# A change to a kernel

A Trainium2 kernel in raw Bass. Each change is traced through the code before it is run; then its result is given, and at the end why.

## The inputs

From the reference program:

~~~python
kernel_name = 'mk_decoder_preln_d2_seqx_r4_845cf4'
~~~

The reference program's inputs, by name, type and shape:

~~~text
x: float32 [8, 112, 512]
ctx_512: float32 [8, 375, 128]
L0_attn_Wq: float32 [512, 2048]
L0_attn_bq: float32 [2048]
L0_attn_Wk: float32 [512, 512]
L0_attn_bk: float32 [512]
L0_attn_Wv: float32 [512, 512]
L0_attn_bv: float32 [512]
L0_attn_Wo: float32 [2048, 512]
L0_attn_bo: float32 [512]
L0_attn_sinks: float32 [32]
L0_xattn_Wq: float32 [2048, 512]
L0_xattn_w_kc_q: float32 [16, 128, 384]
L0_xattn_w_kc_kv: float32 [16, 128, 128]
L0_xattn_W_qr: float32 [16, 384, 64]
L0_xattn_W_kr: float32 [16, 128, 64]
L0_xattn_Wo: float32 [512, 2048]
L0_ffn_w_fc: float32 [2048, 512]
L0_ffn_w_proj: float32 [512, 2048]
L1_attn_Wq: float32 [2048, 512]
L1_attn_Wk: float32 [512, 512]
L1_attn_Wv: float32 [512, 512]
L1_attn_Wo: float32 [512, 2048]
L1_xattn_Wq: float32 [512, 512]
L1_xattn_Wkv_expand: float32 [1024, 128]
L1_xattn_Wout: float32 [512, 512]
L1_ffn_Wg: float32 [2, 512, 8]
L1_ffn_bg: float32 [2, 8]
L1_ffn_Wup: float32 [6, 512, 256]
L1_ffn_bup: float32 [6, 256]
L1_ffn_Wsw: float32 [6, 256, 256]
L1_ffn_bsw: float32 [6, 256]
L1_ffn_Wdn: float32 [6, 256, 512]
L1_ffn_bdn: float32 [6, 512]
L1_ffn_Wsu: float32 [512, 512]
L1_ffn_bsu: float32 [512]
L1_ffn_Wsa: float32 [256, 256]
L1_ffn_bsa: float32 [256]
L1_ffn_Wsd: float32 [512, 512]
L1_ffn_bsd: float32 [512]
~~~

## The kernel

This version passes the check below. Parts that the changes do not touch are left out, as marked.

~~~python
from contextlib import ExitStack
from itertools import islice
import numpy as np
import concourse.bass as bass
from concourse import mybir
F = mybir.dt.float32
R = mybir.dt.float32r
A = mybir.AluOpType
ACT = mybir.ActivationFunctionType
AX = mybir.AxisListType
NB, S, D, L = 8, 112, 512, 375
LP = 384
# ... lines 13 to 54 left out
def build(nc, g):
# ... lines 56 to 63 left out
    with ExitStack() as ctx:
# ... lines 65 to 866 left out
                                last.then_inc(*done("pe_q", "k", hp, half, e_))
                    if hp == 7 and half == 0:
                        e.wait_ge(*upon("act_q", "C", 7))
                        x_scores(e, 0)
        def act_q(e):
            for st in range(2, 10):
                if st < 8:
                    key_hi(e, st)
                    key_query_out(e, st)
                if st == 9:
                    e.activation(expo[:, :], C("ones")[:, 0:1], ACT.Exp)
                if st > 1:
                    hp = st - 2
                    for half in range(2):
                        if hp:
                            e.wait_ge(*upon("pe_q", "k", hp - 1, half, 1))
                        e.wait_ge(*upon("pe_q", "q", hp, half))
                        e.activation(qrh[half][:, 0, :], PS[:, 3 + half, 0:HT], ACT.Copy).then_inc(*done("act_q", "qr", hp, half))
                if st <= 8:
                    token_query_hi(e, st - 1)
                if st > 1:
                    hp = st - 2
                    for half in range(2):
                        h = 2 * hp + 1
                        e.wait_ge(*upon("pe_q", "k", hp, half, 1))
                        e.activation(qx_at(half, h), psv(kbank(half, 1, hp)), ACT.Copy).then_inc(*done("act_q", "o", hp, half))
        def dve_q(e):
            for st in range(2, 10):
                if st < 8:
                    key_lo(e, st)
                if st > 1:
                    hp = st - 2
                    for half in range(2):
                        e.wait_ge(*upon("act_q", "qr", hp, half))
                        e.tensor_tensor(qrh[half][:, 1, :], PS[:, 3 + half, 0:HT], qrh[half][:, 0, :].bitcast(F),
                                        A.subtract).then_inc(*done("dve_q", "qr", hp, half))
                if st <= 8:
                    token_query_lo(e, st - 1)
                if st > 1:
                    hp = st - 2
                    for half in range(2):
                        if hp == 7 and half:
                            x_largest(e, 0)
                        h = 2 * hp
                        e.wait_ge(*upon("pe_q", "k", hp, half, 0))
                        e.tensor_copy(qx_at(half, h), psv(kbank(half, 0, hp))).then_inc(*done("dve_q", "o", hp, half))
                for b in range(NB)[st - 2 + (st > 4):st - 1 + (st > 3)]:
                    rotate_columns(e, b)
        def pool_q(e):
            e.wait_ge(*upon("sp_ct", 1))
            e.wait_ge(*upon("sp_ck", 1))
            for b in range(NB):
                rotate_rows(e, b)
            for i in range(2):
                e.tensor_scalar(kxh[i][:, L:L + 1], C("ones")[:, 0:1], 0.0, None, A.mult)
                last = e.tensor_scalar(kxl[i][:, L:L + 1], C("ones")[:, 0:1], 0.0, None, A.mult)
            last.then_inc(*done("pool_x", "pad"))
            keys_parts(e, 0)
            query_parts(e, 0, 0)
        UX = 64
        def keys_parts(e, b):
            e.wait_ge(*upon("dve_ctx", "k", b if b == 0 else NB - 1))
            if b > 1:
                e.wait_ge(*upon("pe_x", "sc", 8 * b - 9))
            e.tensor_copy(kxh[b % 2][:, 0:L], kvT[:, b, :]).then_inc(*done("pool_x", "kh", b))
            e.wait_ge(*upon("pool_x", "kh", b))
            e.tensor_tensor(kxl[b % 2][:, 0:L], kvT[:, b, :], kxh[b % 2][:, 0:L].bitcast(F), A.subtract).then_inc(*done("pool_x", "k", b))
        def tiles(u):
            return range(2 * (u % 4), min(2 * (u % 4) + 2, 7))
        def slot_of(s):
            return QO[:, 8 * (s % 2) + s // 2, :, :].rearrange("p h s -> p (h s)")
        def query_parts(e, s, i):
            q = slot_of(s)[:, (0, 512)[i]:(512, 896)[i]]
            if s < 2 or s == 8:
                hp, half = (2 + i, 0) if s == 0 else (6 + i, 0) if s == 1 else (7, 1)
                e.wait_ge(*upon("dve_q", "o", hp, half))
                e.wait_ge(*upon("act_q", "o", hp, half))
            if s:
                e.wait_ge(*upon("pe_x", "sc", 4 * s - 3 + 2 * i))
            e.tensor_copy(qxh[i][:, :], q).then_inc(*done("pool_x", "qh", s, i))
# ... lines 947 to 958 stand in the diff
                    e.wait_ge(*upon("dve_x", "rx", u))
                    x_share(e, u).then_inc(*done("pool_x", "p", u))
                if st == 6:
                    rest_w(e, piece["ox", 0][0])
            for i in range(1, 3):
                rest_w(e, piece["ox", i][0])
        def x_share(e, u):
            k, n = u % 4, len(tiles(u))
            return e.tensor_tensor(Sx[k][:, 0:n, 0:L], Sx[k][:, 0:n, 0:L], rx[:, k, 0:n].unsqueeze(2).to_broadcast([P, n, L]), A.mult)
        def x_scores(e, u):
            b, bank, i = u // 8, 2 * (u % 2), u % 4 // 2
            if u % 8 == 0:
                e.wait_ge(*upon("pool_x", "k", b))
            e.wait_ge(*upon("pool_x", "q", u // 4, i))
            if u > 1:
                e.wait_ge(*upon("act_x", "exp", u - 2))
            for t in tiles(u):
                o = t % 4 * 128
                last = mm3(e, PS[:, bank + t % 2, 0:L + 1], qxh[i][:, o:o + 128], qxl[i][:, o:o + 128], kxh[b % 2][:, :],
                           kxl[b % 2][:, :], True, True)
            last.then_inc(*done("pe_x", "sc", u))
        def x_largest(e, u):
            bank, n = 2 * (u % 2), len(tiles(u))
            e.wait_ge(*upon("pe_x", "sc", u))
            e.tensor_reduce(nm[:, u % 4, 0:n], PS[:, bank:bank + n, 0:L], AX.X, A.max, negate=True).then_inc(*done("dve_x", "nm", u))
        def x_values(e, s, j0, j1):
            b = s // 2
            if j0 == 0:
                e.wait_ge(*upon("dve_x", "t", 4 * s + 3))
                e.wait_ge(*upon(f"sp_v4{b % 2}", b, 3))
                if s:
                    e.wait_ge(*upon("act_x", "o", s - 1))
                else:
                    for half in range(2):
                        e.wait_ge(*upon("dve_q", "o", 7, half))
                        e.wait_ge(*upon("act_q", "o", 7, half))
            for j in range(j0, j1):
                for r in range(4):
                    p = slice(32 * r, 32 * r + 32)
                    last = e.matmul(PS[:, 4 + r, 0:224], V4[b % 2][p, j, :], TX[s % 2][p, :, 32 * j:32 * j + 32], start=j == 0,
                                    stop=j == LP // 32 - 1)
            if j1 == LP // 32:
                last.then_inc(*done("pe_x", "pv", s))
        def pe_x(e):
            for st in range(UX + 4):
                s, k = st // 4, st % 4
                if 0 < st < UX:
                    x_scores(e, st)
                if s > 1 and k < 2:
                    x_values(e, s - 2, 4 + 4 * k, 8 + 4 * k)
                if 0 < s <= UX // 4 and k == 3:
                    x_values(e, s - 1, 0, 4 if s < UX // 4 else 12)
                if st == UX:
                    e.wait_ge(*upon("act_x", "exp", UX - 2))
                    value_of(e, 0)
            e.wait_ge(*upon("act_x", "exp", UX - 1))
            value_of(e, 1)
            e.wait_ge(*upon("act_mag", 15))
            e.matmul(PS[:, 2, 0:16], C("ones"), gam[:, :, 8:16], start=True, stop=True).then_inc(*done("pe_thr"))
        def act_x(e):
            def out(s):
                e.wait_ge(*upon("pe_x", "pv", s))
                e.activation(slot_of(s).rearrange("p (t r q) -> p r t q", t=7, r=4),
                             PS[:, 4:8, 0:224].rearrange("p r (t q) -> p r t q", t=7), ACT.Copy).then_inc(*done("act_x", "o", s))
            for st in range(UX + 3):
                s, k = st // 4, st % 4
                if k == 2 and s > 1:
                    out(s - 2)
                if st < UX:
                    bank = 2 * (st % 2)
                    if st > 3:
                        e.wait_ge(*upon("dve_x", "t", st - 4))
                    e.wait_ge(*upon("dve_x", "nm", st))
                    for i in range(len(tiles(st))):
                        last = e.activation(Sx[k][:, i, 0:L], PS[:, bank + i, 0:L], ACT.Exp, bias=nm[:, k, i:i + 1], scale=1.0,
                                            accum_out=sx[:, k, i:i + 1])
# ... lines 1035 to 1049 stand in the diff
            value_hi(e, 1)
            for c in range(4):
                ox_hi(e, c, 1)
        def dve_x(e):
            for st in range(UX + 2):
                if 0 < st < UX:
                    x_largest(e, st)
                if 0 <= st - 1 < UX:
                    u = st - 1
                    k, n = u % 4, len(tiles(u))
                    e.wait_ge(*upon("act_x", "exp", u))
                    e.reciprocal(rx[:, k, 0:n], sx[:, k, 0:n]).then_inc(*done("dve_x", "rx", u))
                if st == 1:
                    e.wait_ge(*upon("pool_ctx", "k", NB - 1))
                    e.wait_ge(*upon("pe_q", "k", 7, 1, 1))
                    for i in range(4):
                        e.memset(Sx[i][:, :, L:LP], 0.0).then_inc(*done("dve_x", "pad", i))
                if st > 1:
                    u = st - 2
                    s = u // 4
                    if u % 4 == 0 and s > 1:
                        e.wait_ge(*upon("pe_x", "pv", s - 2))
                    if u % 4 == 3:
                        e.wait_ge(*upon("dve_x", "rx", u))
                        x_share(e, u).then_inc(*done("dve_x", "p", u))
                        e.wait_ge(*upon("dve_x", "p", u))
                    else:
                        e.wait_ge(*upon("pool_x", "p", u))
                    if u < 4:
                        e.wait_ge(*upon("dve_x", "pad", u))
                    for i, t in enumerate(tiles(u)):
                        last = e.transpose(TX[s % 2][:, t, :], Sx[u % 4][:, i, :])
                    last.then_inc(*done("dve_x", "t", u))
                if st in (56, 58, 60, 62):
                    ox_lo(e, (st - 56) // 2, 0)
            value_lo(e, 0)
            value_lo(e, 1)
            threshold(e)
            for c in range(4):
                ox_lo(e, c, 1)
        OX = 16
        first_ox = piece["ox", 0][0]
        def ox_batches(c, part):
            return (0, NB) if c > 3 else (6 * part, 6 + 2 * part)
        def ox_src(c, part):
            b0, b1 = ox_batches(c, part)
            return QO[:, 8 * (c // 8) + b0:8 * (c // 8) + b1, c % 8, :]
        def ox_part(hl, c, part):
            b0, b1 = ox_batches(c, part)
            return XT[:, hl, c % 4, :].rearrange("p (b s) -> p b s", b=NB)[:, b0:b1, :]
        def ox_hi(e, c, part=1):
            e.wait_ge(*upon("act_x", "o", 2 * ox_batches(c, part)[1] - 1))
            if c > 3:
                e.wait_ge(*upon("pe_ox", "c", c - 4))
            elif part == 0:
                e.wait_ge(*upon("act_mag", 15))
            e.activation(ox_part(0, c, part), ox_src(c, part), ACT.Copy).then_inc(*done("act_ox", "hi", c, part))
        def ox_lo(e, c, part=1):
            e.wait_ge(*upon("act_ox", "hi", c, part))
            e.tensor_tensor(ox_part(1, c, part), ox_src(c, part), ox_part(0, c, part).bitcast(F),
                            A.subtract).then_inc(*done("dve_ox", "lo", c, part))
        def value_bank(j):
            return PS[:, j if j < 2 else 7, :]
        def value_of(e, j):
            k = first_ox + j
            w = has_w(e, k)
            if j == 2:
                e.wait_ge(*upon("act_x", "o", UX // 4 - 1))
            elif j > 2:
                e.wait_ge(*upon("dve_ox", "v", j - 1))
            mm3(e, value_bank(j), w[:, 0, 0:128], w[:, 1, 0:128], w[:, 0, 128:640], w[:, 1, 128:640], True,
                True).then_inc(*done("pe_ox", "v", j))
            freed[k] = "pe_ox", "v", j
        def value_hi(e, j):
            e.wait_ge(*upon("pe_ox", "v", j))
            e.wait_ge(*(upon("pe_ox", "c", j - 4) if j > 3 else upon("dve_x", "t", UX - 1) if j < 3 else
                        upon("pe_x", "pv", UX // 4 - 1)))
            e.activation(VX[j % 4][:, 0, :], value_bank(j), ACT.Copy).then_inc(*done("act_ox", "v", j))
        def value_lo(e, j):
            e.wait_ge(*upon("act_ox", "v", j))
# ... lines 1130 to 1209 left out
        def pe_ox(e):
# ... lines 1211 to 1214 left out
            for c in range(OX - 4):
                e.wait_ge(*upon("dve_ox", "lo", c, 1 if c else 0))
                e.wait_ge(*upon("dve_ox", "v", c))
                for t in range(NT):
# ... lines 1219 to 1224 left out
                    if c == 0 and t == 4:
                        e.wait_ge(*upon("act_x", "o", UX // 4 - 1))
# ... lines 1227 to 1245 left out
        def act_ox(e):
            round_w(e, first_ox + 3)
            for c in range(OX):
                if c < OX - 3:
                    round_w(e, first_ox + c + 4)
                for j in values_at(c):
                    value_hi(e, j)
# ... lines 1253 to 2298 left out
                        add(G, [t])
                        if G == 7 and t:
                            lo(t - 1)
        def pool_moe(e):
            def next_w(k):
                if k + 3 < len(order):
                    rest_w(e, k + 3)
            for G in range(16):
                next_w(up_piece(G))
                if G % 8 == 0:
                    e.wait_ge(*upon("dve_g", "eq", G // 8))
                next_w(sw_piece(G))
                if G % 8 == 1:
                    e.wait_ge(*upon("act_g", "first", G // 8))
                    e.tensor_tensor(gw3[:, :, 8:16], gw[:, :, :], gw3[:, :, 0:8].bitcast(F), A.subtract).then_inc(*done("pool_g", "rest", G // 8))
                if G % 8:
                    next_w(dn_piece(G - 1))
                if G == 1:
                    for t in range(NT):
                        e.wait_ge(*upon("dve_ln", "lne", t, "xn"))
                        e.tensor_tensor(x[:, t, :], x[:, t, :], RES[:, t, :], A.add).then_inc(*done("pool_m", "x", t))
                if G % 8 == 7:
                    next_w(dn_piece(G))
        def sync(e):
            flat = g["x"].rearrange("b s d -> (b s) d")
            def rows(t):
                e.dma_start(x[:, t, :], flat[t * P:(t + 1) * P, :]).then_inc(*landed(f"sp_x{t}"))
            def magnitude(q):
                m = "wpj" if q > 7 else "wfc"
                e.wait_ge(*(upon("act_mag", q - 4) if q > 3 else upon("pe_q", "q", 7, 1)))
                e.dma_start(wsum[q % 4][:, :], g[m][:, q % 8 * 1024:q % 8 * 1024 + 1024]).then_inc(*landed(f"sp_ws{q % 4}", q))
            def weights(m, j):
                out = raw[m][0][:, 2 * j:2 * j + 2, :] if m == 0 or j < 7 else raw[m][1][:, :, :]
                src = g["wpj" if m else "wfc"][:, j * 1024:j * 1024 + 1024].rearrange("p (k n) -> p k n", k=2)
                e.dma_start(out, src).then_inc(*landed(f"sp_raw{m}{j}"))
            rows(0)
            e.dma_start(cst[:, 0:P], g["cst"][:, 0:P]).then_inc(*landed("sp_ident"))
            rows(1)
            load(e, 0)
            load(e, 1)
            rows(2)
            rows(3)
            load(e, 2)
            rows(4)
            e.dma_start(bv[:, :], g["bob"][:, 1, :]).then_inc(*landed("sp_bv"))
            rows(5)
            rows(6)
            load(e, 3)
            e.dma_start(cst[:, P:], g["cst"][:, P:]).then_inc(*landed("sp_cst"))
            e.dma_start(sml[:, :], g["sml"]).then_inc(*landed("sp_sml"))
            load(e, 4)
            e.dma_start(bo[0:S, :], g["bob"][:, 0, :]).then_inc(*landed("sp_bob", "first"))
            e.dma_start(bo[S:P, :], g["bob"][0:P - S, 0, :]).then_inc(*landed("sp_bob"))
            for k in range(5, 18):
                load(e, k)
            o, n = SMALL["bg"]
            e.wait_ge(*upon("sp_sml"))
            b, m = SMALL["bdn"]
            for i in range(2):
                e.dma_start(sml[8 * i + 8:8 * i + 16, b:b + m], g["sml"][0:8, b:b + m]).then_inc(*landed("sp_again", i))
            e.dma_start(sml[S:P, o:o + n], g["sml"][0:P - S, o:o + n]).then_inc(*landed("sp_fix", 0))
            o, n = CONST["tri"]
            e.wait_ge(*upon("sp_cst"))
            e.dma_start(cst[S:P, o:o + n], g["cst"][0:P - S, o:o + n]).then_inc(*landed("sp_fix", 1))
            e.wait_ge(*upon("pe_a0", "pv", U0 - 1))
            e.dma_start(tabT[:, :, :], g["tabT"]).then_inc(*landed("sp_ct", 0))
            e.dma_start(tabK[:, :, :, :], g["tabK"]).then_inc(*landed("sp_ct", 1))
            e.dma_start(kvT[:, :, :], g["ctxT"]).then_inc(*landed("sp_ck", 0))
            e.dma_start(kvr[:, :, :, :], g["ctxK"]).then_inc(*landed("sp_ck", 1))
            for k in range(18, first_ox + 3):
                load(e, k)
            e.wait_ge(*upon("pool_ctx", "k", NB - 1))
            for c in range(3):
                e.dma_start(rotated[:, c * 125:c * 125 + 125, :].rearrange("b p d -> p b d"), kvr[:, c, :, :]).then_inc(*landed("sp_rot", c))
            e.dma_start(rotated[:, L:LP, :].rearrange("b p d -> p b d"), kvr[0:LP - L, 0, :, :]).then_inc(*landed("sp_rot", 3))
            e.wait_ge(*upon("sp_rot", 3))
            def replicate(b):
                if b > 1:
                    e.wait_ge(*upon("pe_x", "pv", 2 * b - 3))
                for r in range(4):
                    e.dma_start(V4[b % 2][32 * r:32 * r + 32, :, :],
                                rotated[b, :, :].rearrange("(j c) d -> c j d", c=32)).then_inc(*landed(f"sp_v4{b % 2}", b, r))
            replicate(0)
            replicate(1)
            for q in range(16):
# ... lines 2384 to 2391 stand in the diff
            for j in range(4):
                weights(0, j)
            load(e, first_ox + 6)
            for j in range(4, 8):
                weights(0, j)
                if j % 2:
                    load(e, first_ox + 5 + j // 2)
            weights(1, 7)
            load(e, first_ox + 9)
            e.wait_ge(*upon("dve_ox", "lo", 7, 1))
            for j in range(7):
                weights(1, j)
                if j % 2:
                    load(e, first_ox + 10 + j // 2)
            for k in range(first_ox + 13, first_ox + 18):
                load(e, k)
            kc = piece["o1", 6][0]
            for k in range(first_ox + 18, kc):
                load(e, k)
            e.wait_ge(*upon("pe_a1", "pv", U1 - 1))
            e.dma_start(kc_[:, :, :], g["ctxT"][:, :, 0:S]).then_inc(*landed("sp_kc"))
            for k in range(kc, len(order)):
                load(e, k)
            flat = g["out"].rearrange("b s d -> (b s) d")
            for t in range(NT):
                e.wait_ge(*upon("dve_m", "sum", 15, t))
                e.dma_start(flat[t * P:(t + 1) * P, :], x[:, t, :]).then_inc(*landed("sp_out", t))
            e.wait_ge(*upon("sp_out", NT - 1))
        def tensor(e):
            for stage in (pe_proj0, pe_att0, pe_o0, pe_q, pe_x, pe_ox, pe_ffn, pe_proj1, pe_att1, pe_o1, pe_q2, pe_att2, pe_o2,
                          pe_moe):
                stage(e)
        def scalar(e):
            for stage in (act_proj0, act_att0, act_o0, act_q, act_x, act_ox, act_ffn, act_proj1, act_att1, act_o1, act_q2,
                          act_att2, act_o2, act_moe):
                stage(e)
        def vector(e):
            for stage in (dve_proj0, dve_att0, dve_o0, dve_q, dve_x, dve_ox, dve_ffn, dve_proj1, dve_att1, dve_o1, dve_q2,
                          dve_att2, dve_o2, dve_moe):
                stage(e)
        def gpsimd(e):
            for stage in (pool_proj0, pool_att0, pool_o0, pool_q, pool_x, pool_ox, pool_ffn, pool_proj1, pool_att1, pool_o1, pool_q2, pool_att2,
                          pool_o2, pool_moe):
                stage(e)
        counting = Counting()
        for program in (tensor, scalar, vector, gpsimd, sync):
            program(counting)
        count.clear()
        live[0] = True
        block = ctx.enter_context(nc.Block())
        @block.sync
        def _(e):
            sync(e)
        @block.tensor
        def _(e):
            tensor(e)
        @block.scalar
        def _(e):
            scalar(e)
        @block.vector
        def _(e):
            vector(e)
        @block.gpsimd
        def _(e):
            gpsimd(e)
def tables():
    f = np.float32
    t = np.arange(L, dtype=f)
    c = np.zeros((128, NCONST), f)
    def put(name, a):
        o, n = CONST[name]
        c[0:a.shape[0], o:o + a.shape[1]] = a
    put("ident", np.eye(128, dtype=f))
    inv = f(1.0) / f(10000.0) ** (np.arange(0, 64, 2, dtype=f) / f(64))
    fr = t[:S, None] * inv[None, :]
    put("cos0", np.tile(np.cos(fr).T, (4, 1)).astype(f))
    put("sin0", np.tile(np.sin(fr).T, (4, 1)).astype(f))
    inv = f(1.0) / f(10000.0) ** (np.arange(0, 128, 2, dtype=f) / f(128))
    fr = t[:, None] * inv[None, :]
    cos, sin = np.repeat(np.cos(fr), 2, axis=1).astype(f), np.repeat(np.sin(fr), 2, axis=1).astype(f)
# ... lines 2472 to 2490 left out
    st = np.zeros((len(where), 128, PW), f)
# ... lines 2492 to 2579 left out
~~~

## The check

Each version is built for the chip and then run in the instruction-level simulator with its race detector on. The run must end, and the outputs must be finite and agree with the reference within bounds. A version can fail by a data race, a semaphore race, a deadlock, NaN or inf, wrong values, a read of memory that it has not written, or a refusal by the build. The simulator fills memory that was never written with NaN and refuses most reads of bytes that still belong to an earlier tile. The race detector takes semaphore waits and drains, with what follows from them, as order. Queue order serves between TensorE's matmuls and transposes, except in the row-tile case below; on another engine it does not order a compute instruction's write after an earlier compute instruction's read, whatever the distance. It also counts as data races, when nothing orders them, two engines on one PSUM bank and 32-partition quadrant, reads included; two matmuls from different row tiles of one tiling mode into one bank and quadrant; and two Pool instructions in which different Q7 cores both read or both write the same 16 partitions, the cores being counted from each operand's start partition. A wait on an engine's compute instruction covers its earlier compute instructions. Most reads of SBUF or PSUM bytes last written under another tensor's name are refused, padding included.

## Change 1, to the kernel above

~~~diff
--- before.py
+++ after.py
@@ -947,12 +947,13 @@
             e.wait_ge(*upon("pool_x", "qh", s, i))
             e.tensor_tensor(qxl[i][:, :], q, qxh[i][:, :].bitcast(F), A.subtract).then_inc(*done("pool_x", "q", s, i))
         def pool_x(e):
+            keys_parts(e, 1)
             for st in range(UX + 1):
                 if st % 4 == 0 and st < UX:
                     query_parts(e, st // 4, 1)
-                if st % 4 == 2 and st + 2 < UX:
+                if st % 4 == 1 and st + 3 < UX:
                     query_parts(e, st // 4 + 1, 0)
-                if st % 8 == 4 and st // 8 + 1 < NB:
+                if st and st % 8 == 0 and st // 8 + 1 < NB:
                     keys_parts(e, st // 8 + 1)
                 if st % 4:
                     u = st - 1
@@ -1035,15 +1036,14 @@
                     last.then_inc(*done("act_x", "exp", st))
                 if st == 4:
                     round_w(e, piece["ox", 0][0])
-                if st % 3 == 2 and 1 <= st // 3 <= 16:
-                    q = st // 3 - 1
+                if st % 3 == 2 and 4 <= st // 3 <= 19:
+                    q = st // 3 - 4
                     e.wait_ge(*upon(f"sp_ws{q % 4}", q))
                     e.activation(wsum[q % 4][:, :], wsum[q % 4][:, :], ACT.Abs,
                                  accum_out=gam[:, q // 8, 8 + q % 8:9 + q % 8]).then_inc(*done("act_mag", q))
                 if st in (55, 57, 59, 61):
                     ox_hi(e, (st - 55) // 2, 0)
-                if st == UX + 1:
-                    value_hi(e, 0)
+            value_hi(e, 0)
             round_w(e, piece["ox", 1][0])
             out(UX // 4 - 1)
             round_w(e, piece["ox", 2][0])
@@ -2384,8 +2384,8 @@
                 magnitude(q)
                 if q == 4:
                     load(e, first_ox + 3)
-                if q > 4 and q % 2 == 1 and q // 2 < NB:
-                    replicate(q // 2)
+                if q > 2 and q % 2 and q < 14:
+                    replicate(q // 2 + 1)
             load(e, first_ox + 4)
             load(e, first_ox + 5)
             e.wait_ge(*upon("pe_x", "pv", UX // 4 - 1))
~~~

### Trace

1. The hunks in order.
   - `pool_x`: `keys_parts(e, 1)` goes to the head. `query_parts(.., 0)` moves from `st % 4 == 2` to `== 1`. Later `keys_parts` move from `st % 8 == 4` to `st % 8 == 0`. Buffers: `kxh/kxl`, `qxh[0]/qxl[0]`; semaphores `pool_x`, `pe_x`, `dve_ctx`, `dve_q`, `act_q`.
   - `act_x`: the `ACT.Abs` pass over `wsum` moves from `st//3` in 1..16 to 4..19. `value_hi(e, 0)` moves from `st == UX + 1` to after the loop. Buffers: `wsum`, `gam`, `VX[0]`, PSUM bank 0; semaphores `sp_ws*`, `act_mag`, `act_ox`, `pe_ox`, `dve_x`.
   - `sync`: `replicate(b)` moves from q = 2b+1 to q = 2b-1. Buffers `V4[b % 2]`; semaphores `sp_v4*`, `pe_x`.

2. Key indices. The head call gives b = 1. The loop gives st = 8 → b = 2, st = 16 → b = 3, and st = 48 → b = 7; at st = 56 the test `st // 8 + 1 < NB` is 8 < 8, false. Every b from 1 to 7 is made once, and b = 0 stays in `pool_q`.

3. Does an early key write overtake its readers? `kxh[b % 2]` is read by `x_scores(u)` with `b = u // 8`. For b = 2 the previous user is b = 0, last u = 7, and the wait is `upon("pe_x", "sc", 8 * b - 9)` = sc 7. For b = 7 it is sc 47, the last of b = 5. b = 1 has no previous reader; the pad tensor_scalar writes only column L, outside `0:L`. The wait on sc closes the reuse. Where `kxh[1]` sits relative to other buffers is in omitted lines.

4. Can the head call block? It waits for `dve_ctx "k"` 7. In `dve_q`, `range(NB)[st - 2 + (st > 4):st - 1 + (st > 3)]` gives 0 at st = 2, 1 at 3, 2 and 3 at 4, and 7 at st = 8. By then Pool has finished `rotate_rows`, key 0 and query (0, 0). `x_scores(0)` in `pe_q` needs just those two, so nothing printed there waits on the new head call. `x_scores(1)` uses i = 0, also already made. The body of `rotate_columns` is omitted.

5. Query parts. At st = 1, s = 1; at st = 5, s = 2; at st = 57, s = 15; st = 61 fails `st + 3 < UX`. The wait is sc 4s-3, so sc 1, 5, 57: the last reader of `qxh[0]` for slot s-1, since i = 0 covers u % 4 in {0, 1}. Overwriting is ordered.

6. Does waiting for sc 5 at Pool st = 5 form a cycle? sc 5 needs exp 3, which needs nm 3, on DVE at st = 3. Before that DVE at st = 2 transposes u = 0 and needs `pool_x "p"` 0, issued at Pool st = 1. At st = 1 Pool first waits for sc 1, which needs only q(0, 0). In general sc(u) needs Pool's share u-5, issued at Pool st u-4. At st = 8 both query (2, 1) and key 2 wait for sc 7, which reaches back to share 2 at Pool st = 3. No cycle here.

7. Sync reuse. `q > 2 and q % 2 and q < 14` gives q = 3 → b = 2, 5 → 3, and 13 → 7; 0 and 1 come before the loop. All eight copies exist. `replicate(b)` still waits for pv 2b-3, the last reader of `V4[b % 2]` for b-2.

8. Can `replicate` hold back a magnitude load that ACT needs? Before an even `magnitude(q)`, `replicate(q/2)` waits for pv q-3, which PE completes at st 4(q-3)+9 = 4q-3. ACT wants that load at st 3q+14. For q = 4 this is PE 13 against ACT 26; for q = 14 it is PE 53 against ACT 56. PE st 53 needs exp 51, issued before ACT st 56. q = 15 adds only `act_mag` 11, at ACT st 47. No cycle. In the other direction `V4` for b = 7 follows `act_mag` 9 (ACT st 41), while `x_values(14)` begins at PE st 63.

9. The Abs pass. `q = st // 3 - 4` with `st % 3 == 2`: q = 0 at st = 14, q = 7 at st = 35, q = 13 at st = 53, q = 14 at st = 56, q = 15 at st = 59. Formerly q = st//3 - 1, so q = 15 fell at st = 50. Which waits on `act_mag` feel the shift? Sync waits for q-4, and PE waits for 15 after its loop. `ox_hi` has one too:
   `elif part == 0: e.wait_ge(*upon("act_mag", 15))`.

10. Where is `ox_hi` with part 0 called? In `act_x`, the same loop: `if st in (55, 57, 59, 61): ox_hi(e, (st - 55) // 2, 0)`. At st = 55, c = 0, so `c > 3` is false, part is 0, and ACT waits for `act_mag` 15. The earlier wait in that call, `act_x "o"` 2·6-1 = 11, is satisfiable: `out(11)` is issued at act st 4·13+2 = 54.

11. Has ACT already issued Abs 15 by st = 55? At st = 55, 55 % 3 = 1, so no Abs is issued there. The last one issued is q = 13 at st = 53. Abs 14 is at st = 56 and Abs 15 at st = 59, both behind the wait on the same ACT queue. The Trainium skill (page "PSUM — Partial Sum Buffer") states that the ScalarE queue is strict FIFO, so nothing behind the wait can run ahead.

12. Could another increment meet the wait? In the printed code the only `done("act_mag", q)` is on the Abs activation. `upon("act_mag", 15)` names the increment of q = 15, and `Counting()` runs all programs first and so knows the later value. The helper bodies are omitted, but waits on an engine's own increments occur elsewhere, as `upon("pool_x", "kh", b)` on Pool shows. No printed line drops such a wait. ACT therefore waits for itself.

13. What stops with it: exp 56 is never issued, so `x_scores(58)` does not start on PE. DVE stops at rx 56, and Pool stops behind them. Sync passes `act_mag` 11; pv 15, which it needs later, never arrives. Before the change Abs 15 at st = 50 stood ahead of st = 55, so the same line was met.

14. `value_hi(e, 0)` after the loop: at st = 66 `out(14)` now comes first, waiting for pv 14, issued at PE st 65. `value_of(e, 0)` stands on PE at st 64 and does not need `value_hi`. Its own wait, t 63, comes from DVE st 65. The move closes, apart from the stop above.

15. The Pool and sync moves close on their printed waits. The shift of the Abs pass does not: `ox_hi(e, 0, 0)` at ACT st = 55 waits for an increment that ACT issues at st = 59. This holds on every schedule and needs no race, and no earlier fault was found in printed lines. The forecast is a deadlock.

Verdict before the run: it deadlocks (chance of passing: 3 in 100).

### Result

The version deadlocked.

~~~text
DeadlockException: Deadlock detected!
simulate(): machine quiescent with 37 timeline(s) still parked — deadlock:
  core 0 I-11612: parked on SemWait { wait: SyncWait { sync_type: semaphore, id: 133, ant_name: Some("act_mag"), wait_mode: sem_ge_imm, wait_value: Some(16), wait_reg: None }, receive_overhead_ns: 8 }
  core 0 I-14404: parked on SemWait { wait: SyncWait { sync_type: semaphore, id: 210, ant_name: Some("act_ox"), wait_mode: sem_ge_imm, wait_value: Some(1), wait_reg: None }, receive_overhead_ns: 7 }
  core 0 I-16999: parked on SemWait { wait: SyncWait { sync_type: semaphore, id: 171, ant_name: Some("dve_x"), wait_mode: sem_ge_imm, wait_value: Some(187), wait_reg: None }, receive_overhead_ns: 35 }
[cut]
~~~

## Trying a fix

Step 11 found this fault. `act_mag` at 16 is `upon("act_mag", 15)`, with ACT itself parked. `act_ox` at 1 is DVE in `ox_lo(e, 0, 0)`; `dve_x` at 187 counts to rx 56, Pool's wait. Abs 15 must precede `ox_hi` yet keep most of its delay.

~~~diff
--- before.py
+++ after.py
@@ -1037,6 +1037,6 @@
                 if st == 4:
                     round_w(e, piece["ox", 0][0])
-                if st % 3 == 2 and 4 <= st // 3 <= 19:
-                    q = st // 3 - 4
+                if st % 3 == 1 and 3 <= st // 3 <= 18:
+                    q = st // 3 - 3
                     e.wait_ge(*upon(f"sp_ws{q % 4}", q))
                     e.activation(wsum[q % 4][:, :], wsum[q % 4][:, :], ACT.Abs,
~~~

Abs q now falls at ACT st 3q+10: Abs 15 at st 55, ahead of `ox_hi` in the body. The new risk is the load behind `replicate`: magnitude 14 needs pv 11 at PE st 53, hence exp 51, and Abs 14 is at st 52, so it closes by one stage. A shift to st 50 would cycle. Magnitude 15 needs only `act_mag` 11, at st 43. Aliasing of `kxh[1]` in omitted lines is the remaining doubt. Chance of passing: 85 in 100.

The patched version passed the check.

The run confirms that Abs 15 at ACT st 55, ahead of `ox_hi`, ends the deadlock, and that magnitude 14 arrives in time; it was not run on a chip. The patch cures the fault and adds no wait. It gives up four of the nine stages by which the change had delayed the Abs pass, and leaves the other moves whole. The try's stated doubt about omitted `kxh[1]` aliasing brought no failure in the check.

## Why change 1 failed

The rule that decides the case: an engine cannot pass a wait whose count only its own later instructions complete. It follows from the code and from the strict FIFO ScalarE queue, which the Trainium skill states on its PSUM page. Before the change `q = st // 3 - 1` put Abs 15 at st 50, ahead of the wait. A chip would hang too (not run): the skill's page on debugging hangs names unsatisfiable semaphore waits as a cause.

The trace in hindsight. Steps 9 to 11 decided it, and they hold. Step 13 is false in "DVE stops at rx 56": rx 56 belongs to DVE st 57, but DVE stops at st 56 in `ox_lo(e, 0, 0)`, after rx 55. Its account of sync passes over `load` bodies that are left out. Step 6 is too general in "sc(u) needs Pool's share u-5": where u is a multiple of four, share u-5 is issued by DVE. Pool itself waits only for odd `sc`, so the step's conclusion stands. Step 12 leaned on omitted helpers; the message's `act_mag` 16 settles that the wait means Abs 15. The patched version keeps the Pool moves, the early `replicate` and the late `value_hi`, and it passed with them. Step 8's comparison for q = 14 becomes PE 53 against ACT 52, which still closes because PE st 53 needs only exp 51.

To carry over. When work inside a software-pipelined loop is delayed, list every wait on any of its increments, the issuing engine's own waits included, and compare the trip numbers. When it is advanced again, recheck the loads that feed it.
